# Steady-state attention loop on the tensor engine regrouped into 64-row half-array matmuls, with scores and value products interleaved per step, and a start-up wait dropped from the scalar engine's casts

A Trainium2 kernel in raw Bass, reviewed for correctness before it was run.

## The reference

~~~python
import numpy as np
import jax
import jax.numpy as jnp
def _softmax(x, axis=-1):
    return jax.nn.softmax(x, axis=axis)
def _gelu(x):
    return jax.nn.gelu(x, approximate=True)
def _silu(x):
    return jax.nn.silu(x)
def _sigmoid(x):
    return jax.nn.sigmoid(x)
def _layernorm(x, axis=-1, eps=1e-05):
    m = jnp.mean(x, axis=axis, keepdims=True)
    v = jnp.var(x, axis=axis, keepdims=True)
    return (x - m) / jnp.sqrt(v + eps)
def _scatter_add(tgt, idx, src, axis=0):
    return tgt.at[idx].add(src)
def _segment_sum(src, seg, n):
    return jax.ops.segment_sum(src, seg, n)
kernel_name = 'mk_sandwich_d1_jaxref_r4_da72ca'
def setup_inputs(seed: int=0):
    np.random.seed(seed)
    _w = jnp.asarray
    def _L0_attn_setup():
        import jax, jax.numpy as jnp
        import numpy as np
        DIM = 256
        DIM_HEAD = 64
        HEADS = DIM // DIM_HEAD
        B, N = (2, 512)
        LN_EPS = 1e-05
        RMS_EPS = 1e-08
        def _rmsnorm(x, gamma):
            d = x.shape[-1]
            norm = jnp.linalg.norm(x, axis=-1, keepdims=True) * d ** (-0.5)
            return x / jnp.maximum(norm, RMS_EPS) * gamma
        def _layernorm(x, gamma, beta):
            mu = jnp.mean(x, axis=-1, keepdims=True)
            var = jnp.var(x, axis=-1, keepdims=True)
            return (x - mu) * jax.lax.rsqrt(var + LN_EPS) * gamma + beta
        key = jax.random.key(seed)
        ks = jax.random.split(key, 8)
        s = DIM ** (-0.5)
        return {'x': jax.random.normal(ks[0], (B, N, DIM), dtype=jnp.float32), 'ln_gamma': jnp.ones((DIM,), jnp.float32), 'ln_beta': jnp.zeros((DIM,), jnp.float32), 'q_gamma': jnp.ones((DIM_HEAD,), jnp.float32), 'k_gamma': jnp.ones((DIM_HEAD,), jnp.float32), 'w_q': jax.random.normal(ks[1], (DIM, DIM), jnp.float32) * s, 'w_k': jax.random.normal(ks[2], (DIM, DIM), jnp.float32) * s, 'w_v': jax.random.normal(ks[3], (DIM, DIM), jnp.float32) * s, 'w_o': jax.random.normal(ks[4], (DIM, DIM), jnp.float32) * s, 'b_o': jnp.zeros((DIM,), jnp.float32)}
    _L0_attn_in = _L0_attn_setup()
    def _L0_ffn_setup():
        import jax, jax.numpy as jnp
        import numpy as np
        B, S, H, E = (2, 2048, 256, 8)
        SCALE = 0.5
        key = jax.random.key(seed)
        k1, k2 = jax.random.split(key)
        x = jax.random.normal(k1, (B, S, H), dtype=jnp.float32)
        gate_w = jax.random.normal(k2, (E, H), dtype=jnp.float32) * 0.02
        coeff = SCALE * (1.0 + 0.05 * jnp.arange(E, dtype=jnp.float32))
        expert_w = coeff[:, None, None] * jnp.eye(H, dtype=jnp.float32)
        return {'x': x, 'gate_w': gate_w, 'expert_w': expert_w}
    _L0_ffn_in = _L0_ffn_setup()
    _d = {'L0_attn_x': _L0_attn_in['x'], 'L0_attn_ln_gamma': _L0_attn_in['ln_gamma'], 'L0_attn_ln_beta': _L0_attn_in['ln_beta'], 'L0_attn_q_gamma': _L0_attn_in['q_gamma'], 'L0_attn_k_gamma': _L0_attn_in['k_gamma'], 'L0_attn_w_q': _L0_attn_in['w_q'], 'L0_attn_w_k': _L0_attn_in['w_k'], 'L0_attn_w_v': _L0_attn_in['w_v'], 'L0_attn_w_o': _L0_attn_in['w_o'], 'L0_attn_b_o': _L0_attn_in['b_o'], 'L0_ffn_gate_w': _L0_ffn_in['gate_w'], 'L0_ffn_expert_w': _L0_ffn_in['expert_w']}
    _x0 = _d['L0_attn_x']
    _d['L0_attn_x'] = jax.random.normal(jax.random.fold_in(jax.random.key(seed), 1), (2, 2048, 256), dtype=_x0.dtype)
    del _x0
    return _d
def reference(L0_attn_x, L0_attn_ln_gamma, L0_attn_ln_beta, L0_attn_q_gamma, L0_attn_k_gamma, L0_attn_w_q, L0_attn_w_k, L0_attn_w_v, L0_attn_w_o, L0_attn_b_o, L0_ffn_gate_w, L0_ffn_expert_w):
    def _L0_attn_ref(x, ln_gamma, ln_beta, q_gamma, k_gamma, w_q, w_k, w_v, w_o, b_o):
        import jax, jax.numpy as jnp
        import numpy as np
        DIM = 256
        DIM_HEAD = 64
        HEADS = DIM // DIM_HEAD
        B, N = (2, 512)
        LN_EPS = 1e-05
        RMS_EPS = 1e-08
        def _rmsnorm(x, gamma):
            d = x.shape[-1]
            norm = jnp.linalg.norm(x, axis=-1, keepdims=True) * d ** (-0.5)
            return x / jnp.maximum(norm, RMS_EPS) * gamma
        def _layernorm(x, gamma, beta):
            mu = jnp.mean(x, axis=-1, keepdims=True)
            var = jnp.var(x, axis=-1, keepdims=True)
            return (x - mu) * jax.lax.rsqrt(var + LN_EPS) * gamma + beta
        h, dh = (HEADS, DIM_HEAD)
        xn = _layernorm(x, ln_gamma, ln_beta)
        def proj(w):
            y = xn @ w.T
            b, n, _ = y.shape
            return y.reshape(b, n, h, dh).transpose(0, 2, 1, 3)
        q = proj(w_q)
        k = proj(w_k)
        v = proj(w_v)
        qn = _rmsnorm(q, q_gamma) * dh ** (-0.5)
        kn = _rmsnorm(k, k_gamma)
        sim = jnp.einsum('bhid,bhjd->bhij', qn, kn)
        attn = jax.nn.softmax(sim, axis=-1)
        out = jnp.einsum('bhij,bhjd->bhid', attn, v)
        b, _, n, _ = out.shape
        out = out.transpose(0, 2, 1, 3).reshape(b, n, h * dh)
        return out @ w_o.T + b_o
    def _L0_ffn_ref(x, gate_w, expert_w):
        import jax, jax.numpy as jnp
        import numpy as np
        B, S, H, E = (2, 2048, 256, 8)
        SCALE = 0.5
        scores = jnp.einsum('bsh,eh->bse', x, gate_w)
        chosen = jnp.argmax(scores, axis=-1)
        onehot = jax.nn.one_hot(chosen, gate_w.shape[0], dtype=x.dtype)
        expert_out = jnp.einsum('bsh,efh->bsef', x, expert_w)
        return x + jnp.einsum('bsef,bse->bsf', expert_out, onehot)
    x = L0_attn_x
    x = x + _layernorm(_L0_attn_ref(_layernorm(x, axis=-1), L0_attn_ln_gamma, L0_attn_ln_beta, L0_attn_q_gamma, L0_attn_k_gamma, L0_attn_w_q, L0_attn_w_k, L0_attn_w_v, L0_attn_w_o, L0_attn_b_o), axis=-1)
    x = x + _layernorm(_L0_ffn_ref(_layernorm(x, axis=-1), L0_ffn_gate_w, L0_ffn_expert_w), axis=-1)
    return x
_drawn_inputs = setup_inputs
def setup_inputs(seed=0):
    import zlib
    import numpy as np
    out = dict(_drawn_inputs(seed))
    spreads = {'L0_attn_ln_gamma': (1.0, 0.2),
     'L0_attn_ln_beta': (0.0, 0.1),
     'L0_attn_q_gamma': (1.0, 0.2),
     'L0_attn_k_gamma': (1.0, 0.2),
     'L0_attn_b_o': (0.0, 0.1)}
    factors = {}
    for name, (base, spread) in spreads.items():
        noise = np.random.default_rng([zlib.crc32(name.encode()), seed]).standard_normal(out[name].shape)
        drawn = base * np.exp(spread * noise) if base else spread * noise
        out[name] = jnp.asarray(drawn.astype(out[name].dtype))
    for name, factor in factors.items():
        out[name] = (out[name] * factor).astype(out[name].dtype)
    return out
~~~

## The kernel before

This version passed the check below.

Parts that the change does not touch are left out, as marked.

~~~python
import math
from contextlib import ExitStack
import concourse.bass as bass
from concourse import mybir
def build(nc, x, wqkvT, woT, weT, wgT, ln_gamma, ln_beta, q_gamma, k_gamma, b_o, out):
    f32, f32r, f16, u32 = mybir.dt.float32, mybir.dt.float32r, mybir.dt.float16, mybir.dt.uint32
    ALU, ACT, AX = mybir.AluOpType, mybir.ActivationFunctionType, mybir.AxisListType
    P = 128
    NB, N, D = x.shape
    DH = q_gamma.shape[0]
    H = D // DH
    KH = D // P
    NE = wgT.shape[1]
    NT = N // P
    TG = 4
    NG = NT // TG
    QB = 1024
    NQB = N // QB
    QT = QB // P
    BANK = 512
    STEPS = NQB * NT
    LAG = 6
    OUT = 2
    NEF, NHI, NLO = 6, 6, 4
    VW = DH + 1 + DH
    VS = VW + 1
    LN_OPS = 2 * TG + 1
    LN_EPS, RMS_EPS = 1e-5, 1e-8
    KSCALE = 32.0
    QMAX = 512.0
    TOP = 10.5
    NTOK = NB * N
    RW = D + 3
    NSL = 2 * -(-(NTOK // P + NE - 1) // 2)
    NPR = NSL // 2
    PASSES = [(0, 0, 2), (0, 2, 4), (1, 0, 2), (1, 2, 3), (1, 3, 4)]
    GATE, PAGE = 5, 21
    MAGIC = 2.0 ** 23
    TIDS = NE + 10
    NRT, NOT, NU = 8, 6, 4
    DG = D + NE
    NP = NT // 2
    with ExitStack() as ctx:
        def sb(name, shape, dt):
            return ctx.enter_context(nc.sbuf_tensor(name, shape, dt))
        def sem(name):
            return ctx.enter_context(nc.semaphore(name))
# ... lines 48 to 62 left out
        XT = NT - (NEF - 4) * QB // D
# ... lines 64 to 118 left out
        dump = [e_f32[:, QB + i * D:QB + (i + 1) * D] for i in range(4)]
        def scratch(at, shape, rows=P):
            n = math.prod(shape)
            a = e_f2[0:rows, at:at + n]
            return a.rearrange("p (a b) -> p a b", b=shape[1]) if len(shape) == 2 else a
        MT = TG * max(gb - ga for _, ga, gb in PASSES)
# ... lines 125 to 145 left out
        banks = ctx.enter_context(nc.psum_tensor("banks", [P, 8 * BANK], f32))
# ... lines 147 to 175 left out
        CQ, CESC, CV, CIV = (c_[:, i:i + 1] for i in range(4))
        tmp = [c_[:, i:i + 1] for i in range(4, 16)]
        def sems(names):
            return [sem("s_" + n) for n in names.split()]
        s_x, s_small, s_wq, s_wo, s_we, s_init, s_sc = (sem("s_" + n) for n in "x small wq wo we init sc".split())
        s_rt = [sem(f"s_rt{i}") for i in range(NRT)]
        s_o = [sem(f"s_o{i}") for i in range(NOT)]
        s_cast = [sem(f"s_cast{i}") for i in range(NHI)]
        s_id, s_ones, s_wf, s_qg, s_q2 = sems("id ones wf qg q2")
        s_xr, s_tid, s_wI, s_wr, s_wl2 = sems("xr tid wI wr wl2")
        s_prep, s_const, s_ws, s_woc, s_wgc, s_bc, s_wm, s_b2, s_bq, s_wl = sems("prep const ws woc wgc bc wm b2 bq wl")
        s_dve, s_dq, s_eps, s_xh, s_ys, s_ss, s_qkn, s_lo, s_vl, s_qe, s_qs, s_mxD, s_nb = sems("dve dq eps xh ys ss qkn lo vl qe qs mxD nb")
        s_EhD, s_El, s_Oev = sems("EhD El Oev")
        s_rl, s_al, s_k1, s_x1, s_b1, s_k2, s_base, s_gs, s_hot, s_pg, s_tab = sems("rl al k1 x1 b1 k2 base gs hot pg tab")
        s_hl, s_uk, s_fin = sems("hl uk fin")
        s_prepA, s_wh, s_bh, s_wt, s_sd, s_yh, s_sq, s_vh, s_nr, s_hi, s_ke, s_mx = sems("prepA wh bh wt sd yh sq vh nr hi ke mx")
        s_E, s_EhA, s_ah, s_y2, s_r1, s_r2, s_xn, s_weh = sems("E EhA ah y2 r1 r2 xn weh")
        s_hh, s_us, s_ur, s_warm = sems("hh us ur warm")
        s_prepP, s_T, s_P, s_T2, s_mxT, s_mxB = sems("prepP T P T2 mxT mxB")
        s_S, s_PV, s_T3, s_Y, s_R, s_TX, s_U, s_WT, s_WG = sems("S PV T3 Y R TX U WT WG")
        x_d = x.rearrange("b (t p) d -> p (b t) d", p=P)
        out_rows = out.rearrange("b n d -> (b n) d")
        rows_d = nc.dram_tensor("rows_d", (NSL * P, RW), f32).ap()
# ... lines 199 to 201 left out
        def spread(ap, axis, n):
            ap = ap.unsqueeze(axis)
            shape = list(ap.shape)
            shape[axis] = n
            return ap.to_broadcast(shape)
        def swapped(at):
            return at * P // BANK % 2
        def groups(body):
            for gi in range(NG):
                body(gi, first=gi == 0, last=gi == NG - 1)
        ALL = H * STEPS
        END = 4
        def act_casts(s):
            return s % ALL == ALL - 3 or s % 8 == 7 and s % ALL < ALL - END
        def dve_casts(s):
            return s % ALL >= ALL - END and not act_casts(s)
        def dma_casts(s):
            return not act_casts(s) and not dve_casts(s)
        def casts(by, s):
            return sum(by(i) for i in range(s + 1))
        def slot_casts(s):
            return sum(dma_casts(i) for i in range(s % NHI, s + 1, NHI))
        block = ctx.enter_context(nc.Block())
        @block.sync
        def _(sp):
# ... lines 227 to 236 left out
            after(sp, s_tid, TIDS)
            sp.dma_start(rows_d.rearrange("(s p) w -> p s w", p=P).bitcast(u32), spread(absent[:, :], 1, NSL)).then_inc(s_init, 16)
            for b in range(0, NB):
                for i in range(NEF - 4):
                    at = XT + i * TG
                    after(sp, s_El, max(s for s in range((b + 1) * ALL) if s % NEF == 4 + i) + 1)
                    sp.dma_start(x_all[:, at:at + TG, :], x_d[:, b * NT + at:b * NT + at + TG, :]).then_inc(s_xr, 16)
                for gi in range(NG if b + 1 < NB else 0):
                    g = (b + 1) * NG + gi
                    after(sp, s_xn, (g - NG + 1) * TG)
# ... lines 247 to 257 left out
        def _(pool):
# ... lines 259 to 264 left out
            for i in range(2 * H):
                pool.memset(rcol[:, i:i + 1], 1.0 if i < H else 1.0 / KSCALE).then_inc(s_ones, 1)
            pool.memset(v_mm[:, :, DH:DH + 1], 1.0).then_inc(s_ones, 1)
            after(pool, s_id, 2)
            for m in (ident, ident16):
# ... lines 270 to 272 left out
            pool.affine_select(out=before16[:, :], in_=ones16[:, :], compare_op=ALU.is_gt, fill=0.0, base=0,
                               pattern=[[1, P]], channel_multiplier=-1).then_inc(s_id, 1)
            pool.iota(second[:, :], [[0, 1]], base=0, channel_multiplier=-1, allow_small_or_imprecise_dtypes=True).then_inc(s_id, 1)
            pool.memset(bq2[:, 3 * D:].bitcast(f32), 0.0).then_inc(s_id, 1)
            after(pool, s_wh, KH + 1)
# ... lines 278 to 280 left out
            pool.iota(tid[:, :], [[P, NB * NT]], base=0, channel_multiplier=1).then_inc(s_tid, 1)
            pool.iota(chunk_id[:, :], [[1, NSL]], base=0, channel_multiplier=0, allow_small_or_imprecise_dtypes=True).then_inc(s_tid, 1)
            pool.memset(absent[:, :], NTOK).then_inc(s_tid, 1)
            pool.memset(zero8[:, :], 0.0).then_inc(s_tid, 1)
# ... lines 285 to 287 left out
            def half_expert(w):
                e, k = w // KH, w % KH
                return raw_we[:, k, e * D:(e + 1) * D]
            def add_identity(w):
                k = w % KH
# ... lines 293 to 297 left out
            def low_expert(w):
                e, k = w // KH, w % KH
                half, cols = half_expert(w), slice(e * D, (e + 1) * D)
                after(pool, s_weh, w + 1)
                pool.tensor_tensor(half, half, wmean[:, w:w + 1].to_broadcast([P, D]), ALU.add).then_inc(s_wr, 1)
# ... lines 303 to 305 left out
            for b in range(0, NB):
                for gi in range(0, NG):
                    for t in range(TG):
# ... lines 309 to 319 left out
                        if b == 0:
                            add_identity(n)
                        if b == 0 and n >= 3:
                            low_expert(n - 3)
                if b == 0:
                    for w in range(NT - 3, NT):
                        low_expert(w)
                for s in range(b * ALL, (b + 1) * ALL):
                    if dma_casts(s):
                        after(pool, s_E, s + 1)
                        after(pool, s_PV, s - NHI + 1)
                        if s < NHI:
                            after(pool, s_init, 16)
                        pool.dma_start(high[s % NHI], whole[s % NEF]).then_inc(s_cast[s % NHI], 16)
                def name_tokens(gi):
                    pool.tensor_copy(x1_all[:, gi * TG:(gi + 1) * TG, D + 2].bitcast(u32), tid[:, (b * NG + gi) * TG:(b * NG + gi + 1) * TG]).then_inc(s_tid, 1)
                def scatter(p):
# ... lines 337 to 339 left out
                    after(pool, s_tid, TIDS + b * NG + gb)
                    after(pool, s_init, 16)
                    for i in range(ga * TG, gb * TG):
                        pool.indirect_dma_start(out=rows_d, out_offset=bass.IndirectOffsetOnAxis(ap=rowat[:, b * NT + i:b * NT + i + 1], axis=0),
                                                in_=x1_all[:, i, :], in_offset=None).then_inc(s_sc, 16)
                after(pool, s_S, (b + 1) * ALL)
                for gi in range(NG):
                    name_tokens(gi)
# ... lines 348 to 350 left out
            for q in range(NPR):
                for t in range(2):
                    after(pool, s_fin, 2 * q + t + 1)
                    pool.indirect_dma_start(out=out_rows, out_offset=bass.IndirectOffsetOnAxis(ap=rt[q % NRT][:, t, D + 2:D + 3].bitcast(u32), axis=0),
                                            in_=ot[q % NOT][:, t, :], in_offset=None, bounds_check=NTOK - 1, oob_is_err=False).then_inc(s_o[q % NOT], 16)
        @block.scalar
        def _(act):
# ... lines 358 to 392 left out
            for b in range(0, NB):
# ... lines 394 to 401 left out
                def squares(n, at, t):
                    after(act, s_P, n + 1)
                    after(act, s_ss, n - 1)
                    act.activation(sq[t % 2], ps_QK[t % 2], ACT.Square).then_inc(s_sq, 1)
                    act.activation(v_mm[:, at * H:(at + 1) * H, 0:DH], ps_V[t % 2].rearrange("p (h d) -> p h d", h=H),
                                   ACT.Copy, scale=CV).then_inc(s_vh, 1)
                    act.activation(x_gate[:, at, :], ps_VG[t % 2][:, D:], ACT.Copy,
# ... lines 409 to 417 left out
                def high_qk(n, t):
                    qn, qs = qk_n[t % 2], qk_s[t % 2]
                    after(act, s_qg, n + 1)
                    after(act, s_T2, n - 1)
                    for first, at in ((0, 2 * DH), (H, 0)) if swapped(n % NT) else ((0, 0), (H, 2 * DH)):
                        act.activation(qs[:, first:, at:at + DH], qn[:, first * DH:].rearrange("p (h d) -> p h d", d=DH), ACT.Copy).then_inc(s_hi, 1)
                def move_q(n, at):
                    if n == 0:
                        after(act, s_wf, 2)
                    after(act, s_T2, n + 1)
                    act.activation(q_T[:, :].rearrange("p (h n) -> p h n", h=H)[:, :, at * P:(at + 1) * P],
                                   ps_TQ.rearrange("p (h n) -> p h n", h=H), ACT.Copy).then_inc(s_qe, 1)
                def move_k(n, at):
                    if b:
                        after(act, s_sc, b * NT * 16)
                    after(act, s_T2, n + 1)
                    act.activation(k_T[:, :, :].rearrange("p a (h n) -> p h a n", h=H)[:, :, :, at * P:(at + 1) * P],
                                   ps_TK.rearrange("p (h a n) -> p h a n", h=H, a=2), ACT.Copy).then_inc(s_ke, 1)
                def a_act(gi, first=False, last=False):
                    g = b * NG + gi
                    for t in range(TG):
                        n, at = g * TG + t, gi * TG + t
                        squares(n, at, t)
                        if not (first and t < 1):
                            high_qk(n - 1, t - 1)
                        norms(n)
                        if t == 0 and not last:
                            root(g + 1)
                        if n == 0:
                            transposed_output_weights()
                        if n == 1:
                            gate_of_output()
                        if b == 0 and n >= 2:
                            high_expert(n - 2)
                        if t == 2 and not last:
                            high_y(g + 1)
                        if not (first and t < 2):
                            move_k(n - 2, at - 2)
                            move_q(n - 2, at - 2)
                after(act, s_Y, b * NP)
                after(act, s_gs, b * NT)
                root(b * NG)
                if b == 0:
                    prepare()
                high_y(b * NG)
                if b == 0:
                    prepare_bias()
                    after(act, s_const, 1)
                groups(a_act)
                end = b * NT + NT
                high_qk(end - 1, NT - 1)
                for t in range(NT - 2, NT):
                    move_k(b * NT + t, t)
                    move_q(b * NT + t, t)
                if b == 0:
                    for w in range(NT - 2, NT):
                        high_expert(w)
                after(act, s_mxB, b + 1)
                act.activation(nm[:, 0:H], bank(0)[:, 0:H], ACT.Sqrt).then_inc(s_mx, 1)
                after(act, s_warm, 2 * b)
                act.activation(warm[:, :], ones[:, 0:1], ACT.Exp).then_inc(s_warm, 1)
                after(act, s_nb, 2 * b + 2)
                def exp_step(hh, h, k):
                    s = hh * STEPS + k
                    after(act, s_S, s + 1)
                    after(act, s_El, s - NEF + 1)
                    act.activation(whole[s % NEF], ps_S[s % ALL % 3], ACT.Exp, bias=bias_of(h), scale=CESC).then_inc(s_E, 1)
                    j = s - 1
                    if j >= b * ALL and act_casts(j):
                        after(act, s_PV, j - NHI + 1)
                        after(act, s_E, j + 1)
                        if j < NHI:
                            after(act, s_init, 16)
                        act.activation(high[j % NHI], whole[j % NEF], ACT.Copy).then_inc(s_EhA, 1)
                def bias_of(h):
                    return nbias[:, h:h + 1]
                def head_act(b, h):
                    hh = b * H + h
                    for k in range(STEPS):
                        exp_step(hh, h, k)
                head_act(b, 0)
                for h in range(1, H):
                    head_act(b, h)
                def high_attention(i):
                    pr = b * NP + i
                    at = i % 2 * 2 * P
                    after(act, s_T3, pr + 1)
                    after(act, s_Y, pr - 3)
                    act.activation(y_both[i // 2 % 2][0][:, :, at:at + 2 * P].rearrange("p k (t c) -> p k t c", t=2), ps_T3[i % 2], ACT.Copy).then_inc(s_ah, 1)
                def y_squares(i):
                    pr = b * NP + i
                    after(act, s_r1, pr - 1)
                    after(act, s_Y, pr + 1)
                    for t in range(2):
                        act.activation(dump[i % 2 * 2 + t], ps_Y[i][t][:, 0:D], ACT.Square, accum_out=vsum[:, i % 2, t:t + 1]).then_inc(s_y2, 1)
                def y_root(i):
                    pr = b * NP + i
                    after(act, s_y2, 2 * pr + 2)
                    after(act, s_k1, pr - 1)
                    act.activation(sd1[:, i % 2, :], vsum[:, i % 2, :], ACT.Sqrt, bias=eps[:, 0:1], scale=1.0 / D).then_inc(s_r1, 1)
                def x1_root(i):
                    pr = b * NP + i
                    after(act, s_b1, pr * 4 + 4)
                    dev = x1_all[:, 2 * i:2 * i + 2, D + 1]
                    act.activation(dev, dev, ACT.Sqrt, bias=eps[:, 0:1]).then_inc(s_r2, 1)
                def x1_normal(i):
                    pr = b * NP + i
                    after(act, s_k2, 2 * pr + 2)
                    for t in range(2):
                        act.activation(x1_all[:, 2 * i + t, 0:D], x_all[:, 2 * i + t, :], ACT.Identity, bias=shift[:, i % 2, t:t + 1],
                                       scale=r2[:, i % 2, t:t + 1]).then_inc(s_xn, 1)
                high_attention(0)
                high_attention(1)
                after(act, s_warm, 2 * b + 1)
                act.activation(warm[:, :], ones[:, 0:1], ACT.Sqrt).then_inc(s_warm, 1)
                after(act, s_S, (b * H + H) * STEPS)
                for i in range(NP):
                    y_squares(i)
# ... lines 536 to 566 left out
        def _(dve):
# ... lines 568 to 592 left out
            def constants():
                dve.tensor_tensor(gq[:, :], qg_row[:, :], kg_row[:, :], ALU.mult).then_inc(s_prep, 1)
                after(dve, s_prep, 7)
                dve.tensor_reduce(tmp[0], gq[:, :], AX.X, ALU.max, apply_absolute_value=True).then_inc(s_prep, 1)
                after(dve, s_prep, 8)
                dve.tensor_scalar(tmp[1], tmp[0], 1e-30, 1.0 / QMAX, ALU.max, ALU.mult).then_inc(s_prep, 1)
# ... lines 599 to 634 left out
            for b in range(0, NB):
# ... lines 636 to 654 left out
                def sums(n, at, t):
                    after(dve, s_sq, n + 1)
                    dve.tensor_reduce(ss[:, :], sq[t % 2].rearrange("p (h d) -> p h d", d=DH), AX.X, ALU.add).then_inc(s_ss, 1)
                    after(dve, s_vh, 2 * n + 2)
                    v = v_mm[:, at * H:(at + 1) * H, :]
                    dve.scalar_tensor_tensor(out=v[:, :, DH + 1:VW], in0=ps_V[t % 2].rearrange("p (h d) -> p h d", h=H),
                                             scalar=CV, in1=v[:, :, 0:DH], op0=ALU.mult, op1=ALU.subtract).then_inc(s_vl, 1)
                def normal_qk(n, t):
# ... lines 663 to 683 left out
                def expert_mean(w):
# ... lines 685 to 688 left out
                    dve.tensor_scalar(wmean[:, w:w + 1], wesum[:, w:w + 1], -1.0 / D, None, ALU.mult).then_inc(s_wm, 1)
                def a_dve(gi, first=False, last=False):
                    g = b * NG + gi
                    for t in range(TG):
                        n, at = g * TG + t, gi * TG + t
                        sums(n, at, t)
                        if t == 0 and not last:
                            group_stats(g + 1, gi + 1)
                        normal_qk(n, t)
                        if n == 1:
                            gate_of_output()
                        if b == 0 and n >= 1:
                            expert_mean(n - 1)
                        if not (first and t < 1):
                            low_qk(n - 1, at - 1, t - 1)
                        if t == 0 and not last:
                            group_normal(g + 1, gi + 1)
                        if t == 2 and not last:
                            low_y(g + 1)
                group_stats(b * NG, 0)
                group_normal(b * NG, 0)
                for p, (pb, ga, gb) in enumerate(PASSES):
                    if pb == b - 1 and gb == NG:
                        page(p)
                after(dve, s_Y, b * NP)
# ... lines 714 to 735 left out
                dve.tensor_scalar(nbias[:, :], nbias[:, :], -KSCALE * math.sqrt(DH), TOP, ALU.mult, ALU.add).then_inc(s_nb, 1)
                def parts(hh, h, k):
                    s = hh * STEPS + k
                    after(dve, s_PV, s - NLO + 1)
                    if act_casts(s):
                        after(dve, s_EhA, casts(act_casts, s))
                    elif dve_casts(s):
                        after(dve, s_E, s + 1)
                        after(dve, s_PV, s - NHI + 1)
                        dve.tensor_copy(high[s % NHI], whole[s % NEF]).then_inc(s_EhD, 1)
                        after(dve, s_EhD, casts(dve_casts, s))
                    else:
                        after(dve, s_cast[s % NHI], 16 * slot_casts(s))
                    dve.tensor_tensor(low[s % NLO], whole[s % NEF], high[s % NHI], ALU.subtract).then_inc(s_El, 1)
                def move_out(h, qb):
                    unit = (b * H + h) * NQB + qb
                    after(dve, s_PV, unit * NT + NT)
                    if unit == b * H * NQB and b:
                        after(dve, s_sc, b * NT * 16)
                    if unit == 0:
                        after(dve, s_wl2, NE * KH)
                    inverse = rl[:, unit % 2, :].rearrange("p (b q) -> p b q", b=2)
                    dve.reciprocal(inverse, ps_O[:, :, :, DH]).then_inc(s_rl, 1)
                    after(dve, s_rl, unit + 1)
                    for i in range(2):
                        at = qb * QT + i * QT // 2
                        dve.tensor_tensor(attn[:, at:at + QT // 2, h, :], ps_O[:, i, :, 0:DH], spread(inverse[:, i, :], 2, DH), ALU.mult).then_inc(s_Oev, 1)
                def head_dve(b, h):
                    hh = b * H + h
                    for k in range(STEPS):
                        if k % NT == OUT and k >= NT:
                            move_out(h, k // NT - 1)
                        if k == OUT and h:
                            move_out(h - 1, NQB - 1)
                        parts(hh, h, k)
                head_dve(b, 0)
                for h in range(1, H):
# ... lines 773 to 790 left out
                def gate_scores(i):
                    at = 2 * i - max(ga for pb, ga, gb in PASSES if pb == b and ga <= i // 2) * TG
                    for t in range(2):
                        dve.scalar_tensor_tensor(out=gs[:, at + t, :], in0=ps_Y[i][t][:, D:], scalar=rs1[:, i % 2, t:t + 1],
# ... lines 795 to 872 left out
                def passes(wanted, i):
                    for p, (pb, ga, gb) in enumerate(PASSES):
                        if pb == b and 2 * gb == i + 1:
                            wanted(p)
                after(dve, s_tid, TIDS)
# ... lines 878 to 928 left out
        def _(pe):
            def products(dst, terms):
                n = len(terms)
                for i, (l, r) in enumerate(terms):
                    ins = pe.matmul(dst, l, r, start=(i == 0), stop=(i == n - 1))
                return ins
            def prepare():
                after(pe, s_ones, 1)
                after(pe, s_small, 128)
                products(ps_gm, [(ones[:, :], raw_wg[:, k, :]) for k in range(KH)]).then_inc(s_prepP, 1)
                after(pe, s_prepA, 4)
                pe.matmul(ps_sum, ones[:, :], part[:, 0:3], start=True, stop=True).then_inc(s_prepP, 1)
            def bias_rows():
                after(pe, s_wq, 16)
                for c0, c1 in ((0, 2 * D), (2 * D, 3 * D)):
                    ins = products(ps_BQ[:, c0:c1], [(spread(bet[:, k], 1, 2), raw_wqkv[:, k, c0:c1]) for k in range(KH)])
                ins.then_inc(s_bq, 1)
            def transposed_output_weights():
                after(pe, s_b2, 1)
# ... lines 948 to 952 left out
                for n in range(KH):
                    ins = pe.matmul(ps_BT[:, n:n + 1], boc[0:1, n * P:(n + 1) * P], ones[0:1, 0:1], start=True, stop=True)
                ins.then_inc(s_WT, 1)
            def gate_of_output():
                after(pe, s_wt, 2)
                for k in range(KH):
                    products(ps_WG[:, k, :], [(wo_T[:, n, k * P:(k + 1) * P], raw_wg[:, n, :]) for n in range(KH)])
                ins = products(ps_BG, [(spread(bo_T[:, n], 1, 2), raw_wg[:, n, :]) for n in range(KH)])
                ins.then_inc(s_WG, 1)
            def transpose_group(g, done):
                for k in range(KH):
                    for t in range(TG):
                        ins = pe.transpose(ps_T[:, k, t * P:(t + 1) * P], xhat[:, t, k * P:(k + 1) * P], ident[:, :])
                ins.then_inc(done, 1)
            def three(t, w_h, w_l, c0, c1, a_h=y_h, a_l=y_l):
                tok = slice(t * P, (t + 1) * P)
                return [(a[:, k, tok], w[:, k, c0:c1]) for a, w in ((a_h, w_h), (a_l, w_h), (a_h, w_l)) for k in range(KH)]
            def project(n, t):
                after(pe, s_qkn, n - 1)
# ... lines 972 to 974 left out
                for i, (l, r) in enumerate(terms):
                    pe.matmul(ps_QK[t % 2], l, r, start=i == 0, stop=False)
                if n == 0:
                    after(pe, s_b2, 1)
                pe.matmul(ps_QK[t % 2], ones2[:, :], bq2[:, 0:2 * D], start=False, stop=True)
                products(ps_VG[t % 2], three(t % TG, wqkv_h, wqkv_l, 2 * D, 3 * D + NE, *y) + [(ones2[:, :], bq2[:, 2 * D:])]).then_inc(s_P, 1)
            def transpose_qk(n, t):
# ... lines 982 to 989 left out
                for h in range(H):
                    for a in range(2):
                        ins = pe.transpose(ps_TK[:, (2 * h + a) * P:(2 * h + a + 1) * P],
                                           qs[:, H + h, a * DH:(a + 2) * DH], ident16[:, :])
                ins.then_inc(s_T2, 1)
            for b in range(0, NB):
                def group_T(g):
                    after(pe, s_xh, g * TG + TG)
                    after(pe, s_ys, g)
                    transpose_group(g, s_T)
                def a_pe(gi, first=False, last=False):
                    g = b * NG + gi
                    for t in range(TG):
# ... lines 1003 to 1007 left out
                        if n == 0:
                            gate_of_output()
                        if t == 1 and not last:
                            group_T(g + 1)
                        if n == 1:
                            after(pe, s_wl, 2)
                        if not (first and t < 1):
                            transpose_qk(n - 1, t - 1)
                after(pe, s_E, b * H * STEPS)
                if b == 0:
                    prepare()
# ... lines 1019 to 1025 left out
                    after(pe, s_ws, KH)
                    after(pe, s_wf, 1)
                after(pe, s_ys, b * NG + 1)
                project(b * NT, 0)
                if b == 0:
                    transposed_output_weights()
                groups(a_pe)
                transpose_qk(b * NT + NT - 1, NT - 1)
                after(pe, s_mxD, 3 * b + 1)
                pe.transpose(bank(0)[0:H, 0:P], qmx[:, :], ident[:, :]).then_inc(s_mxT, 1)
                after(pe, s_mxD, 3 * b + 3)
                pe.matmul(bank(0)[:, 0:H], ones[0:H, :], qmD[:, :], start=True, stop=True).then_inc(s_mxB, 1)
                after(pe, s_mx, b + 1)
                after(pe, s_ke, b * NT + NT)
                after(pe, s_qe, b * NT + NT)
                def scores(hh, h, k):
                    for part in ("cross", "high"):
                        for s in (hh * STEPS + k, hh * STEPS + k + 1):
                            qb, j = s % STEPS // NT, s % NT
                            cross = part == "cross"
                            if cross:
                                after(pe, s_E, s - 2)
                            for c in range(QB // BANK):
                                rows = slice(0, P) if cross else slice(c * DH, (c + 1) * DH)
                                at = h * N + qb * QB + c * BANK
                                ins = pe.matmul(ps_S[s % ALL % 3][:, c * BANK:(c + 1) * BANK],
                                                k_T[rows, 1 - c if cross else c, h * N + j * P:h * N + (j + 1) * P],
                                                q_T[rows, at:at + BANK], start=cross, stop=not cross, skip_group_check=True)
                            if not cross:
                                ins.then_inc(s_S, 1)
                def pv(hh, h, k):
                    s = hh * STEPS + k
                    j, unit = k % NT, hh * NQB + k // NT
                    after(pe, s_El, s + 1)
                    v = v_mm[:, j * H + h, :]
                    for q in range(QT):
                        first = j == 0 and q % (QT // 2) == 0
                        if first:
                            after(pe, s_Oev, 2 * unit - 1 + q // (QT // 2))
                        o = ps_O[:, q // (QT // 2), q % (QT // 2), :]
                        at = slice(q * P, (q + 1) * P)
                        pe.matmul(o, high[s % NHI][:, at], v[:, 0:DH + 1], start=first, stop=False, skip_group_check=True)
                        pe.matmul(o[:, 0:DH], high[s % NHI][:, at], v[:, DH + 1:VW], start=False, stop=False, skip_group_check=True)
                        ins = pe.matmul(o, low[s % NLO][:, at], v[:, 0:DH + 1], start=False, stop=j == NT - 1, skip_group_check=True)
                    ins.then_inc(s_PV, 1)
                def head_pe(b, h):
                    hh = b * H + h
                    for k in range(0, STEPS, 2):
                        scores(hh, h, k)
                        for i in (k - LAG, k - LAG + 1):
                            if i >= 0:
                                pv(hh, h, i)
                            elif h:
                                pv(hh - 1, h - 1, STEPS + i)
                head_pe(b, 0)
                for h in range(1, H):
                    head_pe(b, h)
                after(pe, s_wl, 3)
                after(pe, s_wf, 2)
                def attention_T(i):
                    after(pe, s_Oev, 2 * ((b * H + H) * NQB - (2 if 2 * i < QT else 1)) + 2 * i % QT // (QT // 2) + 1)
                    after(pe, s_al, b * NP + i - 1)
                    for k in range(KH):
                        for t in range(2):
                            ins = pe.transpose(ps_T3[i % 2][:, k, t, :], heads_out[:, 2 * i + t, k * P:(k + 1) * P], ident[:, :])
                    ins.then_inc(s_T3, 1)
                def project_attention(i):
                    after(pe, s_al, b * NP + i + 1)
                    after(pe, s_gs, 2 * (b * NP + i - 1))
                    for t in range(2):
                        ins = products(ps_Y[i][t], three(i % 2 * 2 + t, wo_h, wo_l, 0, DG, *y_both[i // 2 % 2]) + [(ones2[:, :], bo2[:, :])])
                    ins.then_inc(s_Y, 1)
                def ranks(p):
                    b, ga, gb = PASSES[p]
                    nt = (gb - ga) * TG
                    after(pe, s_hot, p * GATE + GATE)
                    after(pe, s_pg, (p - 1) * PAGE + 2)
                    pe.matmul(ps_R[:, 0:nt, :].rearrange("p t e -> p (t e)"), before16[:, :],
                              hot[:, 0:nt, :].rearrange("p t e -> p (t e)"), start=True, stop=False, skip_group_check=True)
                    for t in range(nt):
                        for later in range(t + 1, nt):
                            pe.matmul(ps_R[:, later, :], ones16[:, :], hot[:, t, :], start=False, stop=False, skip_group_check=True)
                        ins = pe.matmul(ps_C, ones16[:, :], hot[:, t, :], start=False, stop=t == nt - 1, skip_group_check=True)
                    ins.then_inc(s_R, 1)
                def passes(i):
                    for p, (pb, ga, gb) in enumerate(PASSES):
                        if pb == b and 2 * gb == i + 1:
                            ranks(p)
                after(pe, s_E, (b * H + H) * STEPS - 1)
                attention_T(0)
                attention_T(1)
                for k in range(STEPS - LAG, STEPS):
                    pv(b * H + H - 1, H - 1, k)
                after(pe, s_E, (b * H + H) * STEPS)
                for i in range(NP):
                    project_attention(i)
                    if i + 2 < NP:
                        attention_T(i + 2)
                    passes(i - 2)
# ... lines 1125 to 1129 left out
            def rows_T(q):
                after(pe, s_rt[q % NRT], (q // NRT + 1) * 16)
                after(pe, s_hl, q - 1)
                for k in range(KH):
                    for t in range(2):
                        ins = pe.transpose(ps_TX[q % 2][:, k, t, :], rt[q % NRT][:, t, k * P:(k + 1) * P], ident[:, :])
                ins.then_inc(s_TX, 1)
            def expert(q):
                after(pe, s_hl, q + 1)
# ... lines 1139 to 1150 left out
def kernel(**inputs):
# ... lines 1152 to 1154 left out
    def get(name):
        return np.asarray(inputs[name])
    we = get("L0_ffn_expert_w")
    arrays = {
# ... lines 1159 to 1169 left out
    arrays = {n: np.ascontiguousarray(a) for n, a in arrays.items()}
    nc = bacc.Bacc("TRN2", target_bir_lowering=False, num_devices=1)
    args = [nc.dram_tensor(n, a.shape, mybir.dt.from_np(a.dtype), kind="ExternalInput").ap() for n, a in arrays.items()]
    x = arrays["x"]
    out = nc.dram_tensor("out", x.shape, mybir.dt.from_np(x.dtype), kind="ExternalOutput").ap()
    build(nc, *args, out)
    return run_bass_kernel_spmd(nc, [arrays], core_ids=[0]).results[0]["out"]
~~~

## The change

The attention loop now issues its score and value matmuls as pairs, one on partitions 0–63 and one on 64–127, so that the two row halves of the array can work at the same time. The two matmuls of a pair always write different PSUM banks. Each `step(s)` mixes the score products of step `s` with the value products of step `s - LAG`, which keeps the engine busy while exponentials and casts catch up. A wait on `s_init` in the scalar engine's cast path, whose guard no cast step satisfies, is removed.

~~~diff
--- before.py
+++ after.py
@@ -485,10 +485,8 @@
                     j = s - 1
                     if j >= b * ALL and act_casts(j):
                         after(act, s_PV, j - NHI + 1)
                         after(act, s_E, j + 1)
-                        if j < NHI:
-                            after(act, s_init, 16)
                         act.activation(high[j % NHI], whole[j % NEF], ACT.Copy).then_inc(s_EhA, 1)
                 def bias_of(h):
                     return nbias[:, h:h + 1]
                 def head_act(b, h):
@@ -1067,17 +1065,54 @@
                         pe.matmul(o, high[s % NHI][:, at], v[:, 0:DH + 1], start=first, stop=False, skip_group_check=True)
                         pe.matmul(o[:, 0:DH], high[s % NHI][:, at], v[:, DH + 1:VW], start=False, stop=False, skip_group_check=True)
                         ins = pe.matmul(o, low[s % NLO][:, at], v[:, 0:DH + 1], start=False, stop=j == NT - 1, skip_group_check=True)
                     ins.then_inc(s_PV, 1)
+                UP, DOWN = slice(0, DH), slice(DH, P)
+                def score_product(s, rows, a, c, start, stop):
+                    h, qb, j = s // STEPS % H, s % STEPS // NT, s % NT
+                    at = h * N + qb * QB + c * BANK
+                    return pe.matmul(ps_S[s % ALL % 3][:, c * BANK:(c + 1) * BANK], k_T[rows, a, h * N + j * P:h * N + (j + 1) * P],
+                                     q_T[rows, at:at + BANK], start=start, stop=stop, skip_group_check=True)
+                def value_products(s, rows, q):
+                    j = s % NT
+                    first = rows == (UP, DOWN)[q // (QT // 2)] and q % (QT // 2) == 0
+                    v = v_mm[rows, j * H + s // STEPS % H, :]
+                    o = ps_O[:, q // (QT // 2), q % (QT // 2), :]
+                    at = slice(q * P, (q + 1) * P)
+                    return ((o, high[s % NHI][rows, at], v[:, 0:DH + 1], first and j == 0),
+                            (o[:, 0:DH], high[s % NHI][rows, at], v[:, DH + 1:VW], False),
+                            (o, low[s % NLO][rows, at], v[:, 0:DH + 1], False))
+                def side_by_side(up, down):
+                    for u, d in zip(up, down):
+                        for out, l, r, start in (u, d):
+                            ins = pe.matmul(out, l, r, start=start, stop=False, skip_group_check=True)
+                    return ins
+                def step(s):
+                    i = s - LAG
+                    unit = i // NT
+                    after(pe, s_E, s - 2)
+                    score_product(s, UP, 0, 0, True, False)
+                    score_product(s, DOWN, 1, 1, True, False)
+                    score_product(s, UP, 1, 0, False, False)
+                    score_product(s, DOWN, 0, 1, False, False)
+                    after(pe, s_El, i + 1)
+                    if i % NT == 0:
+                        after(pe, s_Oev, 2 * unit)
+                    for q in range(QT // 2):
+                        side_by_side(value_products(i, UP, q), value_products(i, DOWN, q + QT // 2))
+                    score_product(s, UP, 0, 1, False, True)
+                    score_product(s, DOWN, 1, 0, False, True).then_inc(s_S, 1)
+                    for q in range(QT // 2):
+                        ins = side_by_side(value_products(i, UP, q + QT // 2), value_products(i, DOWN, q))
+                    ins.then_inc(s_PV, 1)
                 def head_pe(b, h):
                     hh = b * H + h
                     for k in range(0, STEPS, 2):
-                        scores(hh, h, k)
-                        for i in (k - LAG, k - LAG + 1):
-                            if i >= 0:
-                                pv(hh, h, i)
-                            elif h:
-                                pv(hh - 1, h - 1, STEPS + i)
+                        if h == 0 and k < LAG:
+                            scores(hh, h, k)
+                        else:
+                            for s in (hh * STEPS + k, hh * STEPS + k + 1):
+                                step(s)
                 head_pe(b, 0)
                 for h in range(1, H):
                     head_pe(b, h)
                 after(pe, s_wl, 3)
~~~

## The check

The check is the build for the chip, then a run in the instruction-level simulator with its race detector on. The run must end, and the outputs must be finite and agree with the reference within bounds. The ways it can end:

A. it passes
B. a data race: two accesses to the same memory (SBUF, PSUM or DRAM) that nothing orders, a PSUM bank conflict among them
C. a semaphore race: a wait that different increments can meet, or an increment or clear that is not ordered with a wait and can change what the wait sees
D. deadlock or hang: instructions wait on each other for ever, whether the build finds the cycle, the simulator stops, or the run times out
E. NaN or inf turns up in an output or on the way
F. wrong values: finite, but they differ from the reference by more than the check allows
G. a read of memory that was never written or still holds another tile's data, or an access out of bounds
H. the build refuses the kernel: no space, an operand or instruction that the hardware rules do not allow, or a check of the builder such as low-precision accumulation
I. the chip stops the program with an error

## The review, before the run

Sizes: NT=16, STEPS=32, ALL=128, LAG=6, QT=8, NEF=NHI=6, NLO=4, and three score slots of two banks each.

**Removed wait.** The wait applied only when `act_casts(j)` and `j < NHI` both held. `act_casts` needs `s % 8 == 7` or `s % ALL == 125`, so its first true step is 7. The branch was never taken. Steps 0–5 are all DMA casts and still wait on `s_init`.

**Score algebra.** The old code summed, for c=0, `k_T[all, 1]` and `k_T[UP, 0]`; for c=1, `k_T[all, 0]` and `k_T[DOWN, 1]`.
- New c=0: (UP,0) start, (UP,1), (DOWN,1) stop.
- New c=1: (DOWN,1) start, (DOWN,0), (UP,0) stop.

The terms are the same, with one start per bank, issued first. Head, `qb` and `j` derived from the global `s` match the old values, also for b=1 (128 is a multiple of 32).

**Value products and written-bits.** A start clears a whole bank. For bank 0 it is UP q=0 and for bank 1 DOWN q=4, each the first write to its bank when `j == 0`. Later q find clear bits and overwrite; the opposite row half comes in the second loop and adds. Slice comparison in `first` works by value. The six trailing steps still use the old `pv`, with j=10..15, so no start is missing or repeated.

**Coverage.** Scores 0–5 come from `scores`, 6–127 from `step`. Values 0–121 come from `step`, 122–127 from the tail. `s_S` and `s_PV` each get 128 increments per batch, in order.

**PSUM reuse.** `after(pe, s_E, s - 2)` covers exp(s-3), the previous reader of the slot. `after(pe, s_Oev, 2 * unit)` covers both halves of the previous `move_out` before either `ps_O` bank is cleared; the old code waited for 2*unit-1 and then 2*unit. `s_S` sits on the last score matmul and `s_PV` on the last value matmul, relying on in-order PE completion, as the old UP/DOWN score pair did.

**SBUF reuse.** `high` and `low` are released by `s_PV`, after both row halves have been read. `name_tokens` waits for `s_S` at `(b+1)*ALL`, after the final score read of `k_T`. At the end of a unit that finishes inside `step`, PV(i) still implies S(i+6), so `move_out` loses no implied order.

**Deadlock.** S(s) now also needs El ≥ s-5, i.e. parts(s-6).
- parts(s-6) needs PV ≥ s-9, finished in step s-4.
- Its cast needs at most exp(s-5) and PV ≥ s-11, both earlier.
- exp(s) needs El ≥ s-5, the same bound.
- At a unit edge, step 16u+6 needs `move_out(u-1)`, which needs PV = 16u from step 16u+5. DVE gets there after parts(16u+1), which needs PV ≥ 16u-2 and S(16u+1).

No cycle exists.

**Row tiles in one bank.** The Trainium skill's "PSUM — Partial Sum Buffer" says different row tiles writing one bank × quadrant together collide. Neighbouring matmuls here go to different banks: S0/S1, then O0/O1, then S1/S0, then O1/O0. At the change, DOWN on O1 and UP on O1 (q=4) are separated by a DOWN score matmul, which needs the same rows. The same holds for the score banks and across steps.

**Operands.** K=64 at bases 0 and 64 with 128 outputs was already used for scores. Both operands of each new product share their rows.

**Least trusted place.** `side_by_side` always passes `stop=False`, so groups finished inside `step` never receive a stop before `move_out` reads them. The skill's PSUM page says `last_mm` has no observable effect on hardware. All these matmuls pass `skip_group_check=True`, and `ps_R` in `ranks` also has no stop of its own. The remaining doubts are a checker that objects to the open group, or one that wants a semaphore between row tiles sharing a bank.

**Numerics.** Only fp32 summation order changes.

Chances: A 82%, B 6%, C 1%, D 2%, E 1%, F 3%, G 1%, H 3%, I 1%.
Forecast: A

## The result

The version failed with a data race.

~~~text
PsumBankConflict: PSUM bank conflict (core 0): PE WRITE(banks) and the earlier PE WRITE(banks) both use PSUM bank 1, partitions 0-31, and nothing orders them: the earlier instruction is PE instruction #497 and engine PE is only synchronized with PE instructions through #485. PSUM collision: two Tensor Engine matmuls from different row tiles (stationary operands at SBUF partitions 64 and 0, tiling mode 64x128) write the same PSUM bank quadrant (partitions 0-127 and 0-127) without ordering. The PE array runs different row tiles of one tiling mode concurrently; on trn2 this is NRT error 1004 (PSUM_COLLISION) at 4 or more fp32 columns per matmul and silently wrong sums at 1-2 columns. Order the two with a semaphore wait, or put them on different banks. (neuron-cc's scheduler fences such pairs, in a pass concourse does not run; Tile serializes the accesses to each PSUM bank.)
Prior Instruction I-6384 :  PE Matmult out=[dt.float32@banks_set+512:[[4096, 128], [1, 512]]] in=[dt.float16@q_T_set+524800:[[8192, 64], [1, 512]], dt.float16@k_T_set+1049344:[[16384, 64], [1, 128]]] start_tensor_calc=False stop_tensor_calc=False tile_size=(64, 128) tile_position=(64, 0) 
Current Instruction I-6410 :  PE Matmult out=[dt.float32@banks_set+512:[[4096, 128], [1, 512]]] in=[dt.float16@q_T_set+512:[[8192, 64], [1, 512]], dt.float16@k_T_set+768:[[16384, 64], [1, 128]]] start_tensor_calc=False stop_tensor_calc=True tile_size=(64, 128) tile_position=(0, 0) 
~~~

## The repair

A later version passed the same check. Against the failing version:

~~~diff
--- before.py
+++ after.py
@@ -174,18 +174,19 @@
         raw_wo = raw_q[:, KH * 3 * D:KH * 4 * D].rearrange("p (k n) -> p k n", k=KH)
         raw_wg = sb("raw_wg", [P, KH, NE], f32)
         CQ, CESC, CV, CIV = (c_[:, i:i + 1] for i in range(4))
         tmp = [c_[:, i:i + 1] for i in range(4, 16)]
         def sems(names):
             return [sem("s_" + n) for n in names.split()]
         s_x, s_small, s_wq, s_wo, s_we, s_init, s_sc = (sem("s_" + n) for n in "x small wq wo we init sc".split())
         s_rt = [sem(f"s_rt{i}") for i in range(NRT)]
         s_o = [sem(f"s_o{i}") for i in range(NOT)]
+        s_half, s_outer = sems("half outer")
         s_cast = [sem(f"s_cast{i}") for i in range(NHI)]
         s_id, s_ones, s_wf, s_qg, s_q2 = sems("id ones wf qg q2")
         s_xr, s_tid, s_wI, s_wr, s_wl2 = sems("xr tid wI wr wl2")
         s_prep, s_const, s_ws, s_woc, s_wgc, s_bc, s_wm, s_b2, s_bq, s_wl = sems("prep const ws woc wgc bc wm b2 bq wl")
         s_dve, s_dq, s_eps, s_xh, s_ys, s_ss, s_qkn, s_lo, s_vl, s_qe, s_qs, s_mxD, s_nb = sems("dve dq eps xh ys ss qkn lo vl qe qs mxD nb")
         s_EhD, s_El, s_Oev = sems("EhD El Oev")
         s_rl, s_al, s_k1, s_x1, s_b1, s_k2, s_base, s_gs, s_hot, s_pg, s_tab = sems("rl al k1 x1 b1 k2 base gs hot pg tab")
         s_hl, s_uk, s_fin = sems("hl uk fin")
         s_prepA, s_wh, s_bh, s_wt, s_sd, s_yh, s_sq, s_vh, s_nr, s_hi, s_ke, s_mx = sems("prepA wh bh wt sd yh sq vh nr hi ke mx")
@@ -1087,26 +1088,31 @@
                             ins = pe.matmul(out, l, r, start=start, stop=False, skip_group_check=True)
                     return ins
                 def step(s):
                     i = s - LAG
                     unit = i // NT
                     after(pe, s_E, s - 2)
                     score_product(s, UP, 0, 0, True, False)
                     score_product(s, DOWN, 1, 1, True, False)
                     score_product(s, UP, 1, 0, False, False)
-                    score_product(s, DOWN, 0, 1, False, False)
+                    score_product(s, DOWN, 0, 1, False, False).then_inc(s_half, 1)
                     after(pe, s_El, i + 1)
                     if i % NT == 0:
                         after(pe, s_Oev, 2 * unit)
+                    after(pe, s_PV, i)
                     for q in range(QT // 2):
-                        side_by_side(value_products(i, UP, q), value_products(i, DOWN, q + QT // 2))
+                        ins = side_by_side(value_products(i, UP, q), value_products(i, DOWN, q + QT // 2))
+                    ins.then_inc(s_outer, 1)
+                    done = s // ALL * (ALL - LAG) + s % ALL - LAG + 1
+                    after(pe, s_half, done)
                     score_product(s, UP, 0, 1, False, True)
                     score_product(s, DOWN, 1, 0, False, True).then_inc(s_S, 1)
+                    after(pe, s_outer, done)
                     for q in range(QT // 2):
                         ins = side_by_side(value_products(i, UP, q + QT // 2), value_products(i, DOWN, q))
                     ins.then_inc(s_PV, 1)
                 def head_pe(b, h):
                     hh = b * H + h
                     for k in range(0, STEPS, 2):
                         if h == 0 and k < LAG:
                             scores(hh, h, k)
                         else:
~~~

## Which parts matter

Each of these was run through the same check:

- only the part of the repair at lines 183 to 183 (from `s_cast = [sem(f"s_cast{i}") for i in range(NHI)]`) of the failing version: failed with a data race, as before
- the repair without its part at lines 1096 to 1096 (from `score_product(s, DOWN, 0, 1, False, False)`) of the failing version: deadlocked ("DeadlockException: Deadlock detected! / simulate(): machine quiescent with 40 timeline(s) still parked — deadlock: /   core 0 I-1704: parked on SemWait { wait: SyncWait { sync_type: semaphore, id: 209, ant_name: Some("s_S"), wait_mode: sem_ge_imm, wait_value: Some(7), wait_reg: None }, receive_overhead_ns: 4 }")
- the repair without its part at lines 1100 to 1104 (from `for q in range(QT // 2):`) of the failing version: failed with a data race, as before

## Why

**The pair.** The printed offsets identify both matmuls.

- Prior, I-6384: `q_T_set+524800` is 64 × 8192 + 512, so rows from 64 (`DOWN`) and `at` = 512. `k_T_set+1049344` is 64 × 16384 + 768, so `a` = 0 and `j` = 6.
- Current, I-6410: `q_T_set+512` and `k_T_set+768` give the same `at`, `a` and `j` on rows from 0 (`UP`).

With head 0, `qb` 0, `c` 1 and `j` 6, `s % ALL` is 6. That is the first `step` of a batch. The stop flags agree: the prior is `score_product(s, DOWN, 0, 1, False, False)` and the current is `score_product(s, UP, 0, 1, False, True)`. Both write bank 1.

**Why nothing orders them.** Between the two stand 24 value matmuls and the wait on `s_El`, which reports older work. No wait by PE covers the fourth score product. The detector does not take program order as ordering between row tiles of one tiling mode.

Its numbers fit. If only matmuls are numbered, #497 is that product. The three products before it in the step and the eight matmuls of `scores` for steps 4 and 5 come before it, so #485 is the last score matmul of step 3. `after(pe, s_E, s - 2)` gives 4 here, and `exp` of step 3 waits for `s_S` 4.

**Why the older code passed.** In `scores`, `rows = slice(0, P) if cross else slice(c * DH, (c + 1) * DH)` gives bank `c` full-array products and half `c` only. In `pv` every value product uses all rows. The change makes both halves write each score bank and each `ps_O` bank.

**The repair.**

- `s_half` is raised by the fourth score product, and PE waits for it before the fifth. This orders the reported pair.
- `s_outer` is raised by the last matmul of the first value loop and awaited before the second loop, where each half moves to the other `ps_O` bank.
- `after(pe, s_PV, i)` makes the first value loop wait for the preceding value step, whose last writes, within a batch, used the opposite halves.

`done` is 1 at s=6, 122 at s=127 and 123 at s=134, one per call of `step`. The increments sit on the matmuls themselves, so this is real ordering and not only silence for the checker.

**What the runs decide.** Declaring the semaphores alone changes nothing. Leaving out the part at 1100 to 1104, which holds all three waits, the `s_outer` increment and `done`, fails as before, so the `s_half` increment without a wait does not help.

Leaving out the `s_half` increment deadlocks. On PE, the wait on `s_half` comes before the product carrying `.then_inc(s_S, 1)` in the same `step`. PE is the waiter, and nothing holds the missing increment. The three calls of `scores`, two steps each, raise `s_S` to 6, so the printed waiter on `s_S` 7 fits `exp_step` at s=6, which waits for `s + 1`.

**Unrelated.** The removed `s_init` wait could never run, since no `act_casts` step is below `NHI`. The `stop=False` of the value products is unchanged in the passing version.

**Not settled.** No run takes out the `s_PV`, `s_half` or `s_outer` wait singly. That the `ps_O` pairs would also be reported follows from the tool's rule but was not run.

## On a chip

The rule is one of the chip: the Trainium skill's PSUM page reports error 1004 for row tiles of one mode writing one bank and quadrant at 4 or more fp32 columns, and these score products write 512. Whether this pair, with 24 value matmuls between, would really overlap in time is not shown; the `ps_O` changes of half have fewer matmuls between them.

## The review in hindsight

The review stated the governing rule and then closed it on adjacency: "Neighbouring matmuls here go to different banks: S0/S1, then O0/O1, then S1/S0, then O1/O0." It assumed that other matmuls lying between, and sharing rows with one of the two, order a bank's two writers. The detector did not accept that; its message asks for a semaphore wait or different banks.

The precedent it cited, "relying on in-order PE completion, as the old UP/DOWN score pair did", was about where `s_S` and `s_PV` sit, and the passing version keeps those places; it does not bear on the bank. In the old `scores`, bank `c` received half-array products from half `c` alone, so in-order completion between two halves on one bank was never tested there.

A list per bank would have shown it: for c=1 the writers are DOWN, DOWN, UP. Asking next which PE wait lies between the second DOWN and the UP finds only `s_El` and `s_Oev`, neither covering a score product of the same step.

It did name the cause among its remaining doubts, as a checker "that wants a semaphore between row tiles sharing a bank", but gave B 6% and forecast A. The place it trusted least, `stop=False`, was harmless. Its closing of the `s_init` removal was right.

## What to carry to other kernels

When full-array matmuls are split into row halves, list for each PSUM bank which halves write it, across the whole step and into the next one. Wherever a bank passes from one half to the other, look for a wait that covers the earlier half's last matmul; issue order on the tensor engine and other matmuls in between do not count. In the passing version the tensor engine itself waits on semaphores raised by its own matmuls, but the increment and the wait must go in together: here the increment alone still raced and the wait alone deadlocked.
